# A change to a kernel

A Trainium2 kernel in raw Bass. Each change is traced through the code before it is run; then its result is given, and at the end why.

## The inputs

From the reference program:

~~~python
kernel_name = 'mk_gnn_preln_d4_gnn_r8_a1b998'
~~~

The reference program's inputs, by name, type and shape:

~~~text
x: float32 [6250, 256]
src: int32 [100000]
dst: int32 [100000]
edge_type_11: int32 [100000]
edge_type_8: int32 [100000]
L0_gnn_w1_l: float32 [256, 256]
L0_gnn_w1_r: float32 [256, 256]
L0_gnn_b1: float32 [256]
L0_gnn_w2_l: float32 [256, 256]
L0_gnn_w2_r: float32 [256, 256]
L0_gnn_b2: float32 [256]
L1_gnn_W: float32 [8, 256, 256]
L1_gnn_attn_src: float32 [8, 32]
L1_gnn_attn_dst: float32 [8, 32]
L2_gnn_weight: float32 [256, 256]
L2_gnn_bias: float32 [256]
L2_gnn_alpha: float32 [11, 1]
L3_gnn_W: float32 [256, 128]
L3_gnn_attn_l: float32 [2, 64]
L3_gnn_attn_r: float32 [2, 64]
L3_gnn_gat_bias: float32 [128]
L3_gnn_lin_W: float32 [128, 256]
L3_gnn_lin_b: float32 [256]
~~~

## The kernel

This version passes the check below. Parts that the changes do not touch are left out, as marked.

~~~python
import math
from contextlib import ExitStack, contextmanager
import concourse.bass as bass
from concourse import mybir
F32 = mybir.dt.float32
BF16 = mybir.dt.bfloat16
I32 = mybir.dt.int32
ALU = mybir.AluOpType
ACT = mybir.ActivationFunctionType
AX_X = mybir.AxisListType.X
P = 128
N, D, E = 6250, 256, 100000
# ... lines 13 to 17 left out
CE = EC + 1
G = 8
RING = 2 * G
DEEP = 4
RUNS = 4
T = -(-(E // P + NB) // RING) * RING
NIT = T // RING
NH = T // G
GA = 16
NG = T // GA
Q = 4
NQ = GA // Q
CYCLE = 6
REC = 6
TB = -(-T // P)
U = 7
NI = NB // U
R8, H1, D1 = 8, 8, 32
R11 = 11
H3, D3 = 2, 64
F3 = H3 * D3
ACCW = D + H1
NEG = 1e30
PIECES = 4
SHARE = 2
ASIDE = {"e0": 26, "s0p": 90, "s1p": 90, "l1x": 8, "l1f": 10, "n1": 32, "l1p": 300, "l1d": 38, "n2": 30, "l2p": 44, "l3f": 6, "l3w": 4}
BANKS = 2
EMPTY = 64
NEED = 256
EPS = 1e-5
SCAT_HALVES = ((0, 6), (6, 11))
SG = 11
NSG = EC // SG
FRONTS = ((0, 9), (9, 27), (27, 49), (49, NSG))
class Box:
    def __init__(self, nc, tag):
        self.nc, self.tag, self.stack, self.sems = nc, tag, ExitStack(), []
    def __enter__(self):
        return self
    def __exit__(self, *a):
        if self.sems and a[0] is None:
            self.nc.clear_and_free_semaphores(self.sems)
            self.nc.all_engine_barrier()
        return self.stack.__exit__(*a)
# ... lines 62 to 65 left out
    def sem(self, name):
        self.sems.append(self.nc.alloc_semaphore(f"{self.tag}_{name}"))
        return self.sems[-1]
def setup_constants(nc, box, c):
# ... lines 70 to 74 left out
    made = box.sem("indices_made")
# ... lines 76 to 88 left out
def sort_edges(nc, c, ends, t8_d, t11_d, alpha_d, rec_d, pads_d, todo_d, by_dst, by_src,
               x, x_d, h0_d, fresh):
    with Box(nc, "so") as box:
        raw = [box.sb(f"end{k}", [P, CE], I32) for k in range(2)]
# ... lines 93 to 123 left out
        after = box.sb("after", [NB, T])
# ... lines 125 to 136 left out
        filled, loaded, padded, counted, summed, nt_ready, end_summed, after_ready, bk_summed, iota_made = (
            box.sem(x) for x in ("filled", "loaded", "padded", "counted", "summed", "nt_ready",
                                 "end_summed", "after_ready", "bk_summed", "iota_made"))
        placed, ring_full, reloaded = box.sem("placed"), box.sem("ring_full"), box.sem("reloaded")
        scattered = [box.sem(f"scattered{h}") for h in range(2)]
        last_out, held, todo_ready, todo_stored, x_loaded, h_made, h_stored = (
            box.sem(n) for n in ("last_out", "held", "todo_ready", "todo_stored", "x_loaded", "h_made", "h_stored"))
# ... lines 144 to 150 left out
        alpha_in = box.sem("alpha_in")
        with nc.Block() as block:
            @block.sync
            def _(sp):
                sp.wait_ge(filled, 1)
                sources = ((ends[0], raw[0]), (ends[1], raw[1]), (t8_d, t8), (t11_d, t11))
                for d, s in sources:
# ... lines 158 to 161 left out
                sp.dma_start(alpha[:, :], alpha_d.rearrange("r o -> o r").broadcast_to([P, R11])).then_inc(alpha_in, 16)
                for src, dst in node_rows(x_d, x):
                    sp.dma_start(dst, src).then_inc(x_loaded, 16)
# ... lines 165 to 168 left out
                for h, (a, b) in enumerate(SCAT_HALVES):
# ... lines 170 to 175 left out
            def _(pool):
# ... lines 177 to 180 left out
                with nc.gpsimd.Fori(0, NSG) as g:
                    for h, (a, b) in enumerate(SCAT_HALVES):
# ... lines 183 to 191 left out
            def _(act):
                def stage(g, a, b):
# ... lines 194 to 198 left out
                for a, b in SCAT_HALVES:
                    stage(0, a, b)
                for c0, (first, end) in enumerate(FRONTS):
                    act.wait_ge(placed, c0 + 1)
                    with nc.scalar.Fori(max(first - 1, 0), end - 1) as g:
                        for h, (a, b) in enumerate(SCAT_HALVES):
                            act.wait_ge(scattered[h], g * (16 * (b - a)) + 16 * (b - a))
                            stage(g + 1, a, b)
# ... lines 207 to 222 left out
            def _(dve):
                for k in range(2):
                    nc.vector.memset(raw[k][:, EC:CE], P * (P - 1))
# ... lines 226 to 307 left out
                def tile_buckets(k, order):
# ... lines 309 to 321 left out
                    if order.follows is not None:
# ... lines 323 to 326 left out
                        for u in range(GA):
                            first = 1 if u == 0 else 0
# ... lines 329 to 422 left out
def hold(engine, sem, count, held):
    engine.wait_ge(sem, count)
# ... lines 425 to 429 left out
def gather_sum(nc, tag, c, order, index, table, acc, width, weighted=False, count=False, clear=True, load=(), fresh=None, shift=0,
               unpacked=None):
    cols = width + (1 if count else 0)
    with Box(nc, tag) as box:
# ... lines 434 to 437 left out
        if fresh:
# ... lines 439 to 441 left out
            turned = box.ps("turned", [P, 512])
            ranked = [box.ps(f"ranked{h}", [P, 512]) for h in range(2)]
            (keys_made, keys_turned, keys_copied, keys_stored, ranks_made, places_made, permuted, kept) = (
                box.sem(n) for n in ("keys_made", "keys_turned", "keys_copied", "keys_stored", "ranks_made",
                                     "places_made", "permuted", "kept"))
            keys_landed = [box.sem(f"keys_landed{h}") for h in range(2)]
        ready = box.sem("ready")
        seen = box.sem("seen")
        staged = box.sem("indices_staged")
        held = box.sem("held")
        landed = [box.sem(f"rows_landed{j}") for j in range(DEEP)]
        hot_made = box.sem("hot_made")
        summed = box.sem("tiles_summed")
        emptied = box.sem("runs_emptied")
        got = box.sem("got")
        if unpacked:
            records = box.sb("records", [P, T // PIECES, 4], I32)
            piece_in, piece_out = box.sem("piece_in"), box.sem("piece_out")
        with nc.Block() as block:
            @block.sync
            def _(sp):
                for src, dst in load:
                    sp.dma_start(dst, src).then_inc(got, 16)
# ... lines 465 to 469 left out
                if load:
                    sp.wait_ge(got, 16 * len(load))
                if fresh:
# ... lines 473 to 475 left out
                    with nc.sync.Fori(0, NH // DEEP) as g:
                        for j in range(DEEP):
                            k = g * DEEP + j
                            hold(sp, ranks_made, k + 1, held)
                            sp.dma_start(flat(keyrow[j % 2][:, :, :]),
                                         fresh.keys_d[bass.ds(k * G, G), :].rearrange("(o t) e -> o (t e)", o=1)
                                         .broadcast_to([P, G * P])).then_inc(keys_landed[j % 2], 16)
# ... lines 483 to 492 left out
            def _(act):
                def fill(b):
                    if clear:
                        nc.scalar.copy(part[:, b % RUNS, 0:cols], c.zeros[:, 0:cols])
                    else:
                        nc.scalar.copy(part[:, b % RUNS, 0:cols], acc[:, b, 0:cols])
# ... lines 499 to 502 left out
                for b in range(NB):
                    end = act.value_load(order.ends[0:1, b:b + 1], min_val=1, max_val=T + 1)
                    act.wait_ge(summed, end)
                    nc.scalar.copy(acc[:, b, 0:cols], part[:, b % RUNS, 0:cols])
# ... lines 507 to 511 left out
            def _(pe):
                pe.wait_ge(ready, 1)
                for k in range(RUNS):
                    last = nc.tensor.matmul(part[:, k, 0:cols], hot[:, 0, 0, :], rows[:, 0, 0, 0:cols], start=True, stop=True)
                last.then_inc(seen, 1)
                pe.sem_inc(summed, 1)
                def turn_keys(b):
# ... lines 519 to 522 left out
                    nc.tensor.transpose(turned[0:n, 0:P], fresh.key[:, b * P:b * P + n], c.ident[:, :]).then_inc(keys_turned, 1)
                def permute(k, h):
                    pe.wait_ge(places_made, k + 1)
                    pe.wait_ge(kept, k + 1)
                    for u in range(G):
                        last = nc.tensor.matmul(ranked[h][:, u * REC:(u + 1) * REC], place[h][:, u, :],
                                                flat(fresh.fields[:, bass.ds(k * G + u, 1), :]), start=True, stop=True)
                    last.then_inc(permuted, 1)
# ... lines 531 to 533 left out
                with nc.tensor.Fori(0, NH // DEEP) as g:
                    for j in range(DEEP):
# ... lines 536 to 538 left out
                        for u in range(G):
                            pe.wait_ge(emptied, (buckets[u] & 63) + 1)
                            nc.tensor.matmul(flat(part[:, bass.ds(buckets[u] % RUNS, 1), 0:cols]), hot[:, j, u, :],
                                             rows[:, j, u, 0:cols], start=False, stop=True,
# ... lines 543 to 546 left out
            def _(dve):
                nc.vector.memset(rows[:, 0, 0, :], 0.0)
                nc.vector.memset(hot[:, 0, 0, :], 0.0)
                dve.drain().then_inc(ready, 1)
# ... lines 551 to 554 left out
                def stage(k, j):
                    nc.vector.tensor_scalar(idx[:, j, :], index[:, bass.ds(k * G, G)], shift, None,
                                            ALU.arith_shift_right).then_inc(staged, 1)
                    for u in range(G):
                        t = k * G + u
                        last = nc.vector.tensor_scalar(hot[:, j, u, :], c.iota[:, :], order.local[:, bass.ds(t, 1)],
                                                       order.weight[:, bass.ds(t, 1)] if weighted else None,
                                                       ALU.is_equal, ALU.mult if weighted else ALU.bypass)
                    last.then_inc(hot_made, 1)
                def make_fields():
# ... lines 565 to 578 left out
                    for b in range(TB):
                        n = min(P, T - b * P)
                        dve.wait_ge(keys_turned, b + 1)
                        nc.vector.tensor_copy(fresh.keyT[0:n, b, :], turned[0:n, 0:P]).then_inc(keys_copied, 1)
# ... lines 583 to 585 left out
                def rank_tiles(k, h, landed_at):
                    dve.wait_ge(keys_landed[h], landed_at)
                    for u in range(G):
                        last = nc.vector.tensor_scalar(passed[:, u, :], keyrow[h][:, u, :], fresh.key[:, bass.ds(k * G + u, 1)], 0.0,
                                                       ALU.is_lt, ALU.add, accum_out=rank[:, h, u:u + 1])
                    last.then_inc(ranks_made, 1)
                    dve.drain()
                    nc.vector.tensor_tensor(
                        place[h][:, :, :], c.iota[:, :].rearrange("p (o n) -> p o n", o=1).broadcast_to([P, G, P]),
                        rank[:, h, :].rearrange("p (u o) -> p u o", o=1).broadcast_to([P, G, P]),
# ... lines 596 to 600 left out
                for j in range(DEEP):
                    stage(j, j)
# ... lines 603 to 608 left out
                with nc.vector.Fori(0, NH // DEEP - 1) as g:
                    for j in range(DEEP):
# ... lines 611 to 613 left out
                        stage(g * DEEP + (DEEP + j), j)
# ... lines 615 to 621 left out
def store_tiles(sp, turned, dst_d, stored):
    full = T // P
    sp.dma_start(dst_d[0:full * P, :].rearrange("(b p) e -> p b e", p=P), turned[:, 0:full, :]).then_inc(stored, 16)
    sp.dma_start(dst_d[full * P:T, :], turned[0:T - full * P, full, :]).then_inc(stored, 16)
def normalize(nc, tag, c, x, h, load=(), meanwhile=None):
    with Box(nc, tag) as box:
# ... lines 628 to 631 left out
        var_ready, std_ready, scale_ready, loaded = (
            box.sem(n) for n in ("var_ready", "std_ready", "scale_ready", "loaded"))
        bring, scatter = scatter_part(c, box, ASIDE.get(tag, 0))
        with nc.Block() as block:
# ... lines 636 to 639 left out
            def _(dve):
# ... lines 641 to 649 left out
                if meanwhile:
                    dve.wait_ge(loaded, 16 * len(load))
                    meanwhile(dve)
            @block.scalar
            def _(act):
                act.wait_ge(var_ready, 1)
                nc.scalar.activation(rstd[:, :], rstd[:, :], ACT.Sqrt)
                act.drain().then_inc(std_ready, 1)
                act.wait_ge(scale_ready, 1)
                with nc.scalar.Fori(0, NI) as i:
                    for u in range(U):
                        b = i * U + u
                        nc.scalar.activation(h[:, bass.ds(b, 1), 0:D].rearrange("p o d -> p (o d)"),
                                             x[:, bass.ds(b, 1), :].rearrange("p o d -> p (o d)"),
                                             ACT.Relu, bias=shift[:, bass.ds(b, 1)],
                                             scale=rstd[:, bass.ds(b, 1)])
            @block.sync
            def _(sp):
# ... lines 668 to 674 stand in the diff
        loaded, turns, copied = box.sem("loaded"), box.sem("turned"), box.sem("copied")
        blocks = [(raw[k][:, oc, fc * P:(fc + 1) * P], wT[:, fc, oc * P:(oc + 1) * P])
                  for k, (w_d, wT) in enumerate(pairs)
                  for fc in range(w_d.shape[1] // P) for oc in range(w_d.shape[0] // P)]
        bring, scatter = scatter_part(c, box, ASIDE.get(tag, 0))
        with nc.Block() as block:
            @block.gpsimd
            def _(pool):
                scatter(pool)
# ... lines 684 to 691 stand in the diff
            def _(pe):
                pe.wait_ge(loaded, 16 * len(pairs))
                for n, (src, _) in enumerate(blocks):
                    if n >= 2:
                        pe.wait_ge(copied, n - 1)
                    nc.tensor.transpose(turned[n % 2][:, 0:P], src, c.ident[:, :]).then_inc(turns, 1)
            @block.vector
            def _(dve):
# ... lines 700 to 714 stand in the diff
            def _(pool):
                scatter(pool)
            @block.sync
            def _(sp):
# ... lines 719 to 724 stand in the diff
                    for src, d in store:
                        stores += store_buckets(sp, src, d, i * U, (i + 1) * U, stored)
                if stores:
                    sp.wait_ge(stored, 16 * stores)
            @block.scalar
# ... lines 730 to 735 stand in the diff
                        at = 0
                        for k, (src, n, scale) in enumerate(sources):
                            a = src[:, bass.ds(b, 1), 0:n * P].rearrange("p o d -> p (o d)")
                            last = nc.scalar.activation(stage[:, u % 4, at:at + n * P], a, ACT.Copy,
                                                        scale=1.0 if scale is None else scale[:, bass.ds(b, 1)])
                            last.then_inc(staged, 1)
                            at += n * P
            @block.tensor
            def _(pe):
                def turn(b, u):
                    pe.wait_ge(staged, b * len(sources) + len(sources))
                    pe.wait_ge(copied, b + (U if u == 0 else U - 1))
                    for k in range(chunks):
                        last = nc.tensor.transpose(turned[u % 2][:, k * P:(k + 1) * P],
                                                   stage[:, u % 4, k * P:(k + 1) * P], c.ident[:, :])
                    last.then_inc(turns, 1)
                pe.wait_ge(ready, 1)
                with nc.tensor.Fori(0, NI) as i:
                    turn(i * U, 0)
                    for u in range(U):
                        b = i * U + u
                        if u + 1 < U:
                            turn(b + 1, u + 1)
                        pe.wait_ge(copied, b + U + 1)
                        pe.wait_ge(finished, b + (2 if u == 0 else 1))
                        for k in range(chunks):
                            last = nc.tensor.matmul(result[u % 2][:, 0:cols], turned_sb[:, u % 4, k * P:(k + 1) * P],
                                                    weights[k], start=(k == 0), stop=(k == chunks - 1))
                        last.then_inc(product, 1)
            @block.vector
            def _(dve):
                if load:
                    dve.wait_ge(got, 16 * len(load))
                if before:
                    before(dve)
                dve.sem_inc(copied, U)
                dve.sem_inc(finished, 2)
                dve.drain().then_inc(ready, 1)
                def copy_turned(b, u):
                    dve.wait_ge(turns, b + 1)
                    nc.vector.tensor_copy(turned_sb[:, u % 4, :], turned[u % 2][:, 0:chunks * P]).then_inc(copied, 1)
                with nc.vector.Fori(0, NI) as i:
                    copy_turned(i * U, 0)
                    for u in range(U):
# ... lines 780 to 782 left out
                        dve.wait_ge(product, b + 1)
                        finish(dve, b, result[u % 2][:, 0:cols]).then_inc(finished, 1)
def flat(ap):
    return ap.rearrange("p o d -> p (o d)")
def table_of(nc, engine, table, tile, n, high):
    _, values = nc.values_load_multi_w_load_instructions(
        table[0:1, bass.ds(tile, n)], engines=[engine], min_val=0, max_val=high,
        skip_runtime_bounds_check_because="counted or clipped within these bounds where it is made")
# ... lines 791 to 795 left out
def scatter_part(c, box, n):
    if not n:
        return (lambda sp: None), (lambda pool: None)
    first = c.src_given
    c.src_given += n
    part = box.sb("records", [P, n, 5], I32)
    fed, given = box.sem("records_in"), box.sem("records_given")
    def bring(sp):
        sp.dma_start(part[:, :, :], c.todo_d[:, first:first + n, :]).then_inc(fed, 16)
# ... lines 805 to 812 left out
def each_group(engine, step):
    cycles = NG // CYCLE - 1
    with engine.Fori(0, cycles) as g:
# ... lines 816 to 823 left out
def attention(nc, tag, c, order, index, table, width, H, R, floor, near, sums, room, ring, breaks_d, later=None, shift=0):
    D1 = width // H
    C = D1 + 1
    cols = H * C
    TH = GA * H
    PC = 3 * H + (0 if floor else 1)
    SPAN = GA + 1
    with Box(nc, tag) as box:
        rows = room[:, 0:ring * GA * cols].rearrange("p (u c) -> p u c", c=cols)
# ... lines 833 to 861 left out
        names = ("held", "ready", "staged", "hot_made", "hotb_made", "hotT_made", "near_spread", "scored", "turned", "scanned",
                 "turned_back", "split", "delivered", "topped", "top_spread", "lowered", "weighed", "fell", "shrunk",
                 "follows_made", "messages", "summed", "eased", "seen", "emptied")
        (held, ready, staged, hot_made, hotb_made, hotT_made, near_spread, scored, turned, scanned, turned_back, split,
         delivered, topped, top_spread, lowered, weighed, fell, shrunk, follows_made, messages, summed, eased, seen, emptied) = (
            box.sem(n) for n in names)
        landed = [box.sem(f"landed{h}") for h in range(ring)]
        row_in = box.sem("row_in")
        breaks_in = [box.sem(f"breaks_in{h}") for h in range(2)]
        fed = [box.sem(f"fed{h}") for h in range(2)]
        scattered = [box.sem(f"scattered{h}") for h in range(2)]
        with nc.Block() as block:
            @block.sync
            def _(sp):
                def bring_row(k):
                    hold(sp, hotT_made, k + 1, held)
                    sp.dma_start(local_row[:, :], c.locals_d[bass.ds(k * GA, GA), :].rearrange("(o t) e -> o (t e)", o=1)
                                 .broadcast_to([P, GA * P])).then_inc(row_in, 16)
# ... lines 880 to 883 left out
                sp.wait_ge(ready, 1)
# ... lines 885 to 902 left out
            def _(pool):
                pool.wait_ge(ready, 1)
                def gather(g, j):
                    k, slot = g * CYCLE + j, j % ring
                    hold(pool, staged, k + 1, held)
# ... lines 908 to 921 left out
            def _(act):
                act.wait_ge(ready, 1)
# ... lines 924 to 927 left out
                def repeat_follows(k, h):
                    act.wait_ge(topped, k + 1)
                    nc.scalar.copy(follows[h][:, 0:H * SPAN].rearrange("p (h s) -> p h s", h=H),
                                   order.follows[:, bass.ds(k, 1), :].broadcast_to([P, H, SPAN])).then_inc(follows_made, 1)
# ... lines 932 to 975 left out
            def _(pe):
                pe.wait_ge(ready, 1)
                def spread_near(k, h, u0):
# ... lines 979 to 982 left out
                    def one(u):
                        if R == 1:
                            last = nc.tensor.matmul(ps_near[:, u, :], hotT[h][:, u, :],
                                                    flat(near[:, bass.ds(buckets[u - u0], 1), :]), start=True, stop=True)
                        for i in range(3 if R > 1 else 0):
                            last = nc.tensor.matmul(ps_near[:, u, :], hotT[h][:, u, :],
                                                    flat(near[:, bass.ds(buckets[u - u0], 1), i * NC:(i + 1) * NC]),
                                                    start=(i == 0), stop=(i == 2))
                        if u == GA - 1:
                            last.then_inc(near_spread, 1)
                    return one
                def turn_scores(k, h):
                    pe.wait_ge(scored, k + 2)
                    hold(pe, scanned, k + 1, held)
                    nc.tensor.transpose(ps_turn[0:TH, 0:P], score[h][:, :, :].rearrange("p u h -> p (u h)"),
                                        c.ident[:, :]).then_inc(turned, 1)
# ... lines 999 to 1002 left out
                def deliver(k, h):
# ... lines 1004 to 1006 left out
                    for u in range(GA):
                        last = nc.tensor.matmul(ps_tile[:, u * PC:(u + 1) * PC], hotb[h][:, u, :], parts[:, u, :],
                                                start=True, stop=True)
                    last.then_inc(delivered, 1)
                def spread_top(k, h):
                    pe.wait_ge(topped, k + 3)
                    pe.wait_ge(lowered, k + 1)
                    for u in range(GA):
                        last = nc.tensor.matmul(ps_top[:, u * 3 * H:(u + 1) * 3 * H], hotT[h][:, u, :],
# ... lines 1016 to 1036 left out
                for b in range(BANKS):
                    last = nc.tensor.matmul(part[:, b, 0:cols], c.zeros[:, 0:P], c.zeros[:, 0:cols], start=True, stop=True)
# ... lines 1039 to 1046 left out
                def step(g, j):
# ... lines 1048 to 1051 left out
                    first = half(0)
# ... lines 1053 to 1071 left out
            def _(dve):
# ... lines 1073 to 1087 left out
                def make_hot(k, h):
                    for u0 in range(0, GA, G):
                        last = nc.vector.tensor_tensor(
# ... lines 1091 to 1093 left out
                    last.then_inc(hot_made, 1)
# ... lines 1095 to 1098 left out
                def make_scores(g, j):
                    k, slot = g * CYCLE + j, j % ring
                    out = score[j % 2]
                    src = rows[:, slot * GA:slot * GA + GA, :].rearrange("p u (h c) -> p u h c", h=H)[:, :, :, D1]
# ... lines 1103 to 1130 left out
                def scan(g, j):
                    k, h = g * CYCLE + j, j % 2
                    dve.wait_ge(breaks_in[h], turn_of(g, j, 2) * 16)
                    dve.wait_ge(turned, k + 1)
# ... lines 1135 to 1155 left out
                def find_tops(k, h):
# ... lines 1157 to 1161 left out
                    if not floor:
                        nc.vector.tensor_scalar(present[:, :], tile[:, :, 3 * H], 1.0, NEG, ALU.subtract, ALU.mult)
                        dve.drain()
                        nc.vector.tensor_tensor(by_tile, by_tile,
                                                present[:, :].rearrange("p (u o) -> p u o", o=1).broadcast_to([P, GA, H]), ALU.add)
# ... lines 1167 to 1194 left out
                def shrink_first(k):
# ... lines 1196 to 1200 left out
                    a = flat(part[:, bass.ds(bucket % BANKS, 1), 0:cols]).rearrange("p (h c) -> p h c", h=H)
                    nc.vector.tensor_tensor(a, a, shrink[:, :].rearrange("p (h o) -> p h o", o=1).broadcast_to([P, H, C]), ALU.mult)
                    dve.drain().then_inc(eased, 1)
                def weigh_rows(k, slot):
                    dve.wait_ge(weighed, k + 1)
                    for q in range(NQ):
                        u0 = slot * GA + q * Q
                        m = rows[:, u0:u0 + Q, :].rearrange("p u (h c) -> p u h c", h=H)
                        nc.vector.tensor_tensor(m[:, :, :, 0:D1], m[:, :, :, 0:D1], m[:, :, :, D1:C].broadcast_to([P, Q, H, D1]),
# ... lines 1210 to 1248 left out
def arrange_edges(nc, tag, c, order, fresh, alpha_d, locals_d, breaks, weight_d, x):
    kept = fresh.kept
    with Box(nc, tag) as box:
# ... lines 1252 to 1258 left out
        turned = [box.ps(f"turned{k}", [P, 512]) for k in range(2)]
        loaded, local_made, turns, copied, runs_made, backs, back_copied, stored, weighted = (
            box.sem(n) for n in ("loaded", "local_made", "turns", "copied", "runs_made", "backs", "back_copied", "stored", "weighted"))
        bring, scatter = scatter_part(c, box, ASIDE["e0"])
        with nc.Block() as block:
# ... lines 1264 to 1267 left out
            def _(sp):
                bring(sp)
                sp.dma_start(alpha[:, :], alpha_d.rearrange("r o -> o r").broadcast_to([P, R11])).then_inc(loaded, 16)
                sp.wait_ge(runs_made, 1)
                store_tiles(sp, localTb, locals_d, stored)
                n = 2
                for heads, breaks_d in breaks:
                    by_head = breaks_d.rearrange("(t h) e -> t h e", h=heads)
                    for hd in range(heads):
                        store_tiles(sp, fresh_run, by_head[:, hd, :], stored)
                        n += 2
                sp.wait_ge(weighted, 1)
                sp.dma_start(weight_d, weight[:, :]).then_inc(stored, 16)
                sp.wait_ge(stored, 16 * (n + 1))
            @block.tensor
            def _(pe):
                pe.wait_ge(local_made, 1)
                for b in range(TB):
                    n = min(P, T - b * P)
                    if b >= 2:
                        pe.wait_ge(copied, b - 1)
                    nc.tensor.transpose(turned[b % 2][0:n, 0:P], order.local[:, b * P:b * P + n], c.ident[:, :]).then_inc(turns, 1)
                pe.wait_ge(runs_made, 1)
                for b in range(TB):
                    n = min(P, T - b * P)
                    pe.wait_ge(copied, TB - 1 + (b % 2))
                    if b >= 2:
                        pe.wait_ge(back_copied, b - 1)
                    nc.tensor.transpose(turned[b % 2][:, 0:n], run_end[0:n, b, :], c.ident[0:n, 0:n]).then_inc(backs, 1)
            @block.vector
            def _(dve):
# ... lines 1299 to 1306 left out
                for b in range(TB):
                    n = min(P, T - b * P)
                    dve.wait_ge(turns, b + 1)
                    nc.vector.tensor_copy(localT[0:n, b, :], turned[b % 2][0:n, 0:P]).then_inc(copied, 1)
# ... lines 1311 to 1326 left out
                    nc.vector.tensor_scalar(scratch[:, :], kept[:, :, 4], float(r), alpha[:, r:r + 1], ALU.is_equal, ALU.mult)
                    dve.drain()
                    nc.vector.tensor_tensor(weight[:, 0:T], weight[:, 0:T], scratch[:, :], ALU.add)
                    dve.drain()
                dve.drain().then_inc(weighted, 1)
                for b in range(TB):
                    n = min(P, T - b * P)
                    dve.wait_ge(backs, b + 1)
                    nc.vector.tensor_copy(order.run_end[:, b * P:b * P + n], turned[b % 2][:, 0:n]).then_inc(back_copied, 1)
def store_buckets(sp, src, dst_d, b0, b1, stored):
    full = min(b1, dst_d.shape[0] // P)
    sp.dma_start(dst_d[b0 * P:full * P, :].rearrange("(b p) d -> p b d", p=P), src[:, b0:full, :]).then_inc(stored, 16)
    if full < b1:
        sp.dma_start(dst_d[full * P:, :], src[0:LAST, full, :]).then_inc(stored, 16)
    return 1 + (full < b1)
def sage(nc, tag, c, x, h, acc, own_d, wl_d, wr_d, b_d, residual, store=()):
    with Box(nc, tag) as box:
# ... lines 1344 to 1354 stand in the diff
            dve.drain()
            nc.vector.reciprocal(c.rdeg[:, :], c.rdeg[:, :])
            c.rdeg_made = True
        def finish(dve, b, ps):
            if not residual:
                out = flat(h[:, bass.ds(b, 1), :])
                nc.vector.tensor_tensor(out, ps, bias[:, :], ALU.add)
                dve.drain()
                return nc.vector.tensor_scalar(out, out, 0.0, None, ALU.max)
            out = flat(x[:, bass.ds(b, 1), :])
            nc.vector.tensor_tensor(out, out, ps, ALU.add)
            dve.drain()
# ... lines 1367 to 1373 stand in the diff
        offset = box.sb("offset", [P, blocks, heads])
        inside = box.sb("inside", [P, blocks, heads])
        attn = box.sb("attn", [P, 2, blocks])
        spread = box.sb("spread", [P, blocks, 2, heads])
        folded = [box.ps(f"folded{k}", [P, 512]) for k in range(len(lhs))]
        made, loaded, ready, done = (box.sem(n) for n in ("made", "loaded", "ready", "done"))
        bring, scatter = scatter_part(c, box, ASIDE.get(tag, 0))
        with nc.Block() as block:
            @block.gpsimd
            def _(pool):
                pool.iota(offset[:, :, :], pattern=[[P, blocks], [-width, heads]], base=0, channel_multiplier=1,
                          allow_small_or_imprecise_dtypes=True).then_inc(made, 1)
                scatter(pool)
            @block.sync
            def _(sp):
                bring(sp)
                for s, d in enumerate(attn_ds):
# ... lines 1391 to 1395 left out
            def _(dve):
# ... lines 1397 to 1406 left out
                dve.drain().then_inc(ready, 1)
                dve.wait_ge(done, 1)
                n = rels * 2 * heads
                for fc in range(len(lhs)):
                    for s in range(2):
                        nc.vector.tensor_copy(
                            dst[:, fc, s, :, :],
                            folded[fc][:, 0:n].rearrange("p (r s h) -> p r s h", r=rels, s=2)[:, :, s, :])
            @block.tensor
            def _(pe):
                pe.wait_ge(ready, 1)
                for fc in range(len(lhs)):
                    for r in range(rels):
                        at = r * 2 * heads
                        for k in range(blocks):
                            last = nc.tensor.matmul(folded[fc][:, at:at + 2 * heads], lhs[fc][r][k],
                                                    spread[:, k, :, :].rearrange("p s h -> p (s h)"),
                                                    start=(k == 0), stop=(k == blocks - 1))
                last.then_inc(done, 1)
def relation_tables(nc, tag, c, h, wT, scoreT, rows_d, near):
    RH = R8 * H1
    with Box(nc, tag) as box:
        stage = box.sb("stage", [P, 4, D])
# ... lines 1430 to 1432 left out
        turned = [box.ps(f"turned{k}", [P, 512]) for k in range(2)]
        result = [box.ps(f"result{k}", [P, 512]) for k in range(5)]
        ready, staged, turns, copied, made_a, made_v, product = (
            box.sem(n) for n in ("ready", "staged", "turned", "copied", "made_a", "made_v", "product"))
        stored, slots_free = box.sem("stored"), box.sem("slots_free")
        bring, scatter = scatter_part(c, box, ASIDE["l1p"])
        with nc.Block() as block:
# ... lines 1440 to 1443 left out
            def _(sp):
                bring(sp)
                with nc.sync.Fori(0, NI) as i:
                    for u in range(U):
# ... lines 1448 to 1450 left out
                        sp.dma_start(rows_d[bass.ds(b * P, P), :], out[:, u % 2, :, :, :].rearrange("p r h c -> p (r h c)")).then_inc(stored, 16)
                        sp.wait_ge(stored, b * 16 + 16)
                        sp.sem_inc(slots_free, 1)
            @block.scalar
            def _(act):
                act.wait_ge(ready, 1)
                def stage_block(b, u):
                    act.wait_ge(copied, b + (U - 2))
                    nc.scalar.copy(stage[:, u % 4, :], flat(h[:, bass.ds(b, 1), 0:D])).then_inc(staged, 1)
                with nc.scalar.Fori(0, NI) as i:
                    stage_block(i * U, 0)
                    for u in range(U):
# ... lines 1463 to 1466 left out
                        for j in range(2):
                            act.wait_ge(product, b * 5 + (j + 1))
# ... lines 1469 to 1471 left out
            def _(pe):
                def turn(b, u):
                    pe.wait_ge(staged, b + 1)
                    pe.wait_ge(copied, b + (U if u == 0 else U - 1))
                    for k in range(2):
                        last = nc.tensor.transpose(turned[u % 2][:, k * P:(k + 1) * P],
                                                   stage[:, u % 4, k * P:(k + 1) * P], c.ident[:, :])
                    last.then_inc(turns, 1)
                pe.wait_ge(ready, 1)
                with nc.tensor.Fori(0, NI) as i:
                    turn(i * U, 0)
                    for u in range(U):
# ... lines 1484 to 1486 left out
                        pe.wait_ge(copied, b + U + 1)
                        for j in range(5):
# ... lines 1489 to 1494 left out
                            for k in range(2):
                                last = nc.tensor.matmul(result[j][:, 0:n], turned_sb[:, u % 4, k * P:(k + 1) * P],
                                                        w[:, k, :], start=(k == 0), stop=(k == 1))
                            last.then_inc(product, 1)
            @block.vector
            def _(dve):
                dve.sem_inc(copied, U)
# ... lines 1502 to 1504 left out
                dve.drain().then_inc(ready, 1)
                def copy_turned(b, u):
                    dve.wait_ge(turns, b + 1)
                    nc.vector.tensor_copy(turned_sb[:, u % 4, :], turned[u % 2][:, 0:D]).then_inc(copied, 1)
                with nc.vector.Fori(0, NI) as i:
                    copy_turned(i * U, 0)
                    for u in range(U):
# ... lines 1512 to 1515 left out
                        for j in range(2, 4):
                            dve.wait_ge(product, b * 5 + (j + 1))
                            nc.vector.tensor_copy(out[:, u % 2, 2 * j:2 * j + 2, :, 0:D1].rearrange("p r h c -> p (r h) c"),
                                                  result[j][:, :].rearrange("p (k c) -> p k c", c=D1)).then_inc(made_v, 1)
                        dve.wait_ge(product, b * 5 + 5)
# ... lines 1521 to 1531 left out
def on_vector(nc, tag, c, loads, body):
    with Box(nc, tag) as box:
        loaded = box.sem("loaded")
        bring, scatter = scatter_part(c, box, ASIDE.get(tag, 0))
        with nc.Block() as block:
# ... lines 1537 to 1540 left out
            def _(sp):
                bring(sp)
                for dst, src in loads:
                    sp.dma_start(dst, src).then_inc(loaded, 16)
# ... lines 1545 to 1549 left out
def row_bias(d, n):
    return d.rearrange("(o d) -> o d", o=1).broadcast_to([P, n])
def over_columns(ap, n):
    return ap.rearrange("p (b o) -> p b o", o=1).broadcast_to([P, NB, n])
def over_nodes(ap, n):
    return ap.rearrange("p (o d) -> p o d", o=1).broadcast_to([P, NB, n])
def layer1(nc, c, a, x, acc, sums, order, room):
    rows_d = nc.dram_tensor("l1_rows", [NPAD, R8 * ACCW], F32).ap()
    with Box(nc, "l1") as box:
        near = box.sb("near", [P, NB, 3 * R8 * H1], BF16)
        with Box(nc, "l1t") as b:
            wT = b.sb("wT", [P, 2, R8 * D])
            scoreT = b.sb("scoreT", [P, 2, 2 * R8 * H1])
            raw = acc[:, 0:2 * R8, 0:D]
# ... lines 1564 to 1588 left out
def layer2(nc, c, a, x, acc, by_dst, by_src, prepare3):
    support_d = nc.dram_tensor("support", [NPAD, D], F32).ap()
# ... lines 1591 to 1596 left out
    with Box(nc, "l2") as box:
        w = box.sb("w", [P, 2, D])
        bias = box.sb("bias", [P, D])
        project(nc, "l2p", c, [(acc, 2, None)], [w[:, 0, :], w[:, 1, :]], D,
                lambda dve, b, ps: nc.vector.tensor_scalar(flat(acc[:, bass.ds(b, 1), 0:D]), ps, 1.0, None, ALU.mult),
                load=[(w[:, :, :], a["L2_gnn_weight"].rearrange("(c p) o -> p c o", p=P)),
                      (bias[:, :], row_bias(a["L2_gnn_bias"], D)), (by_dst.weight[:, :], c.weight_d)],
                store=[(acc[:, :, 0:D], support_d)])
# ... lines 1605 to 1638 left out
def layer3(nc, c, a, x, acc, sums, order, room, out_d, v):
    cols = COLS3
    w, lin, lin_b, gat_b = v.w, v.lin, v.lin_b, v.gat_b
    rows_d = nc.dram_tensor("l3_rows", [NPAD, H3 * C3], F32).ap()
    with Box(nc, "l3") as box:
# ... lines 1644 to 1647 left out
        project(nc, "l3p", c, [(acc, 2, None)], [w[:, 0, :], w[:, 1, :]], cols,
                lambda dve, b, ps: nc.vector.tensor_scalar(flat(acc[:, bass.ds(b, 1), 0:cols]), ps, 1.0, None, ALU.mult),
                store=[(acc[:, :, 0:H3 * C3], rows_d), (x, c.x_d)])
# ... lines 1651 to 1678 left out
        def finish(dve, b, ps):
# ... lines 1680 to 1686 left out
def fresh_edges(nc, x, order):
    f = Order()
    at = 0
# ... lines 1690 to 1706 left out
def build(nc, a, out_d):
    c = Consts()
    c.x_d = nc.dram_tensor("x_parked", [NPAD, D], F32).ap()
    with Box(nc, "k") as top:
# ... lines 1711 to 1728 left out
        h1_d = nc.dram_tensor("h1", [NPAD, D], F32).ap()
# ... lines 1730 to 1744 left out
        with Box(nc, "b1") as b:
            h = b.sb("h", [P, NB, D])
            sage(nc, "s0", c, x, h, acc, h0_d, a["L0_gnn_w1_l"], a["L0_gnn_w1_r"], a["L0_gnn_b1"], False,
                 store=[(h, h1_d)])
        gather_sum(nc, "g1", c, by_dst, by_dst.rel_other, h1_d, acc, D, shift=3, load=node_rows(a["x"], x))
        with Box(nc, "b2") as b:
            h = b.sb("h", [P, NB, D])
            sage(nc, "s1", c, x, h, acc, h1_d, a["L0_gnn_w2_l"], a["L0_gnn_w2_r"], a["L0_gnn_b2"], True,
                 store=[(x, c.x_d)])
# ... lines 1754 to 1777 left out
~~~

## The check

Each version is built for the chip and then run in the instruction-level simulator with its race detector on. The run must end, and the outputs must be finite and agree with the reference within bounds. A version can fail by a data race, a semaphore race, a deadlock, NaN or inf, wrong values, a read of memory that it has not written, or a refusal by the build. The simulator fills memory that was never written with NaN and refuses most reads of bytes that still belong to an earlier tile.

## Change 1, to the kernel above

~~~diff
--- before.py
+++ after.py
@@ -668,7 +668,7 @@
                 bring(sp)
                 for dst, src in load:
                     sp.dma_start(dst, src).then_inc(loaded, 16)
-def transpose_weights(nc, tag, c, pairs, raw=None, early=()):
+def transpose_weights(nc, tag, c, pairs, raw=None):
     with Box(nc, tag) as box:
         raw = raw or [box.sb(f"raw{k}", [P, w_d.shape[0] // P, w_d.shape[1]]) for k, (w_d, _) in enumerate(pairs)]
         turned = [box.ps(f"turned{k}", [P, 512]) for k in range(2)]
@@ -684,8 +684,6 @@
             @block.sync
             def _(sp):
                 bring(sp)
-                for src, dst, got in early:
-                    sp.dma_start(dst, src).then_inc(got, 16)
                 for k, (w_d, _) in enumerate(pairs):
                     sp.dma_start(raw[k][:, :, :], w_d.rearrange("(c p) f -> p c f", p=P)).then_inc(loaded, 16)
             @block.tensor
@@ -700,15 +698,15 @@
                 for n, (_, dst) in enumerate(blocks):
                     dve.wait_ge(turns, n + 1)
                     nc.vector.tensor_copy(dst, turned[n % 2][:, 0:P]).then_inc(copied, 1)
-def project(nc, tag, c, sources, weights, cols, finish, before=None, load=None, store=()):
+def project(nc, tag, c, sources, weights, cols, finish, before=None, load=None, store=(), own=None):
     chunks = sum(n for _, n, _ in sources)
     with Box(nc, tag) as box:
         stage = box.sb("stage", [P, 4, chunks * P])
         turned_sb = box.sb("turned_sb", [P, 4, chunks * P])
         turned = [box.ps(f"turned{k}", [P, 512]) for k in range(2)]
         result = [box.ps(f"result{k}", [P, 512]) for k in range(2)]
-        ready, staged, turns, copied, product, finished, got, stored = (
-            box.sem(n) for n in ("ready", "staged", "turned", "copied", "product", "finished", "got", "stored"))
+        ready, staged, turns, copied, product, finished, got, stored, own_in = (
+            box.sem(n) for n in ("ready", "staged", "turned", "copied", "product", "finished", "got", "stored", "own_in"))
         bring, scatter = scatter_part(c, box, ASIDE.get(tag, 0))
         with nc.Block() as block:
             @block.gpsimd
@@ -719,6 +717,9 @@
                 bring(sp)
                 for dst, src in load or []:
                     sp.dma_start(dst, src).then_inc(got, 16)
+                for i in range(NI if own else 0):
+                    sp.dma_start(own[1][:, i * U:(i + 1) * U, :],
+                                 own[0][i * U * P:(i + 1) * U * P, :].rearrange("(b p) d -> p b d", p=P)).then_inc(own_in, 16)
                 stores = 0
                 for i in range(NI if store else 0):
                     sp.wait_ge(finished, 2 + (i + 1) * U)
@@ -730,6 +731,8 @@
             def _(act):
                 act.wait_ge(ready, 1)
                 with nc.scalar.Fori(0, NI) as i:
+                    if own:
+                        act.wait_ge(own_in, i * 16 + 16)
                     for u in range(U):
                         b = i * U + u
                         act.wait_ge(copied, b + (U - 2))
@@ -1344,11 +1347,8 @@
         wlT = box.sb("wlT", [P, 2, D])
         wrT = box.sb("wrT", [P, 2, D])
         bias = box.sb("bias", [P, D])
-        own_in = box.sem("own_in")
-        transpose_weights(nc, tag + "w", c, [(wl_d, wlT), (wr_d, wrT)],
-                          early=[(own_d.rearrange("(b p) d -> p b d", p=P), h[:, :, :], own_in)])
+        transpose_weights(nc, tag + "w", c, [(wl_d, wlT), (wr_d, wrT)])
         def before(dve):
-            dve.wait_ge(own_in, 16)
             if c.rdeg_made:
                 return
             nc.vector.tensor_scalar(c.rdeg[:, :], acc[:, :, D], 1.0, None, ALU.max)
@@ -1367,7 +1367,7 @@
             return nc.vector.tensor_tensor(out, out, bias[:, :], ALU.add)
         project(nc, tag + "p", c, [(acc, 2, c.rdeg), (h, 2, None)],
                 [wlT[:, 0, :], wlT[:, 1, :], wrT[:, 0, :], wrT[:, 1, :]], D, finish, before=before, store=store,
-                load=[(bias[:, :], b_d.rearrange("(o d) -> o d", o=1).broadcast_to([P, D]))])
+                load=[(bias[:, :], b_d.rearrange("(o d) -> o d", o=1).broadcast_to([P, D]))], own=(own_d, h))
 def fold_attention(nc, tag, c, lhs, attn_ds, heads, width, dst):
     blocks, rels = heads * width // P, len(lhs[0])
     with Box(nc, tag) as box:
~~~

### Trace

1. The hunks in order.
 - `transpose_weights` loses the parameter `early`, and its sync block loses the loop that issued the `early` DMAs.
 - `project` gains `own=None` and a semaphore `own_in`.
 - The sync block of `project` gains NI DMAs from `own[0]` into `own[1]`, each `.then_inc(own_in, 16)`.
 - The scalar block of `project` gains `act.wait_ge(own_in, i * 16 + 16)` at the top of each `Fori` trip.
 - `sage` loses its own `own_in`, the single whole-tensor load of `h`, and `dve.wait_ge(own_in, 16)` in `before`.
 - `sage` passes `own=(own_d, h)` to `project`.

2. Removed names. The remaining call in `sage`, `transpose_weights(nc, tag + "w", c, [(wl_d, wlT), (wr_d, wrT)])`, passes no `early`. Does anything still name the old `own_in` of `sage`? `before` no longer does. Whether another caller passes `early` lies in left-out lines. The new `own_in` belongs to the Box of `project`, so it is cleared at that Box's exit.

3. Shapes. The bucket loops are NI trips of U = 7. N = 6250 needs 49 buckets of 128, which gives NB = 49, NI = 7 and 6272 rows.
 - Trip 0: `own[1][:, 0:7, :]` from rows 0 to 895, rearranged to 128 x 7 x 256.
 - Trip 3: buckets 21 to 27, rows 2688 to 3583.
 - Trip 6: buckets 42 to 48, rows 5376 to 6271.
 `h1_d` is declared `[NPAD, D]`, and the removed line rearranged all of `own_d` by P against `h[:, :, :]`, so the pieces cover the same bytes. The destination is SBUF, partition is dim 0, and the inner run is 256 floats, so the operand is legal.

4. Contents of the source. For `s1` the source is `h1_d`, stored by the `s0` projection. That sync block ends with `sp.wait_ge(stored, 16 * stores)`, over every store issued. `gather_sum` stands between and reads the same tensor. The move makes the read later, so it creates no earlier read.

5. Write hazards on `h`. In `s0`, `finish` writes `h[:, b, :]`. Can the DMA for bucket b land after that write? The finish of b waits `product >= b + 1`, whose matmul follows the transpose, which waits `staged >= b * 2 + 2`. That staging activation read `h[:, b]` after `own_in >= i * 16 + 16`. So this question reduces to whether that wait proves piece i landed. The store of `h` to `h1_d` sits behind `finished` and depends on the same fact.

6. Who waits for `h` now? Readers are the activations `src[:, bass.ds(b, 1), 0:n * P]` with `src` = `h` for k = 1, and these are on the scalar engine. The old order was: one DMA, vector waits the full 16, then `dve.drain().then_inc(ready, 1)`, and scalar waits `ready`. The new `ready` covers `load`, which is `bias`, but not `h`. Only the new scalar wait covers `h`.

7. Progress. The sync engine issues the seven loads with no wait between them, before its first `sp.wait_ge(finished, ...)`. The total is 7 * 16 = 112. The scalar waits are 16, 32, 48, 64, 80, 96 and 112. The last equals the total, so no trip lacks increments, and the final wait also sees every increment before the Box clears the semaphore. No cycle arises: the loads depend on nothing in the loop. Other `project` callers have `own` None, so neither loop nor wait is built.

8. Does `own_in >= 16` mean that piece 0 has landed? All seven DMAs are in flight on one semaphore. The Trainium skill's DMA page states that one DMA is spread over up to 16 SDMA engines that finish independently, each posting +1 after its own data, and that completion is not FIFO per issuing engine. With 128 partitions as the slowest dim on SBUF and in the rearranged source, k = 16 for each piece.
 - Trip 0: engines 0 to 14 finish piece 0 and give 15. Engine 0 finishes piece 1 and gives 16. The wait for 16 passes while engine 15's part of piece 0, partitions 92 to 95 and 124 to 127 by the swizzle, may still be missing.
 - Trip 3: the wait for 64 can be met by 15 + 15 + 15 + 15 from pieces 0 to 3 with four from piece 4.
 - Trip 6: the wait for 112 needs every increment, so it is sound.
 The first six waits can be met by different sets of increments.

9. Does anything else order the pieces? Is there a wait between two of the new `sp.dma_start` lines? None is printed: the Python loop emits them back to back. Is there a barrier between the loads and the scalar loop? `act.wait_ge(ready, 1)` comes from vector after `got`, a different semaphore holding only the `bias` load. The skill page says an earlier DMA on the same queue is not guaranteed to have written when a later one completes, and the `bias` load says nothing about pieces issued behind it. The same page names this pattern and reports stale partitions on trn2 until each in-flight buffer had its own semaphore.

10. How the surrounding code counts. `got`, in `project`, is waited only at `16 * len(load)`, the total. `keys_landed`, `landed`, `breaks_in` and `fed` are lists, one semaphore per slot. In `relation_tables`, the store is followed by `sp.wait_ge(stored, b * 16 + 16)` before the next is issued. These waits are either on a total or on an outstanding set kept apart. The new wait is neither.

11. Remaining places. `stage` slots and `copied` counts are untouched. In `s1`, `finish` writes `x` and not `h`, so only the read side matters there. For `c.rdeg`, `before` still ends through `dve.drain().then_inc(ready, 1)`, and the first scale read by scalar follows `ready`. No buffer is added; one semaphore per projection is.

12. Ranking. Shapes, totals, progress and source contents close. The partial-count wait on seven concurrent DMAs does not close. It is structural on every schedule: increments of piece 1 can meet the wait meant for piece 0. The unordered read of `h` behind it is the consequence, so the likely first report is about the semaphore, at the first such wait in `s0p`. Values might come out right if the pieces happen to land in order, but the race detector is expected to object to the ambiguous wait.

Verdict before the run: it fails with a semaphore race (chance of passing: 10 in 100).

### Result

The version failed with a semaphore race.

~~~text
SemaphoreRace: Activation (I-57820) waits for semaphore $109 s0p_own_in >= 16, which can be met by SP (I-4822) (incremented it to 16) and also by SP (I-4828) (incremented it to 112): on hardware the wait may pass after either.
~~~

## Trying a fix

Step 8 found this. Activation's wait for `s0p_own_in` >= 16 is its first trip; SP I-4822, which reached 16, is likely piece 0, and SP I-4828, which reached 112, likely piece 6, all seven in flight. Each wait needs later pieces' increments ordered behind those it counts.

~~~diff
--- before.py
+++ after.py
@@ -721,4 +721,5 @@
                     sp.dma_start(own[1][:, i * U:(i + 1) * U, :],
                                  own[0][i * U * P:(i + 1) * U * P, :].rearrange("(b p) d -> p b d", p=P)).then_inc(own_in, 16)
+                    sp.wait_ge(own_in, i * 16 + 16)
                 stores = 0
                 for i in range(NI if store else 0):
~~~

Sync now issues piece i + 1 only after `own_in` holds all 16 * (i + 1), so no later increment can stand in for a missing one, and scalar still starts after piece 0. Sync's waits depend only on its own loads, so no cycle arises; the first store wait merely comes later. No semaphore or buffer is added. The remaining risk is a second fault that the first report hid. Chance of passing: 91 in 100.

The patched version passed the check.

The run confirms that issuing the pieces one at a time clears the report; the patched version was not run on a chip. It cures the fault but adds more order than needed: no two pieces overlap any more, and `sp` reaches its first `finished` wait only after the last piece. The cause's "Each wait needs" is too strict: increments ordered after the wait itself would also be safe. Which pieces I-4822 and I-4828 are was inferred. No other place to mend is printed.

## Why change 1 failed

A wait for part of a count that several DMAs share is safe only if each increment that it does not count is ordered after the wait or after the increments that it counts. The message reports a wait that breaks this rule, and by the Trainium skill's DMA page a partial count does not identify the DMA that landed. An activation can read stale parts of `h`, so a chip can be harmed too. Before the change, one load and `dve.wait_ge(own_in, 16)`, its whole total, stood before `ready`.

The trace in hindsight. The forecast before the run was right. Step 8 decided it, and step 9 excluded an intervening wait. The message settles the doubt in step 12 by naming the semaphore race at the first wait in `s0p`. Step 2 left callers of `early` in left-out lines open. Steps 3 and 7 use NB = 49, derived from N because its line is left out. Step 7's statement about all other callers of `project` also rests partly on left-out lines. The patched version passed with the same seven loads and the same totals, which bears out step 7 on progress. The stale read described in steps 8 and 12 was not observed in a run.

To carry over. When one DMA is split into several on one semaphore, check whether any wait asks for less than the total while more than one of them is in flight. If one does, the increments that it does not count must be ordered after the wait or after the increments that it counts, for example by a wait before the next issue. Otherwise give each piece its own semaphore, or wait for the total.
